# A change to a kernel

A Trainium2 kernel in Tile for eight cores. Each change is traced through the code before it is run; then its result is given, and at the end why.

## The inputs

From the reference program:

~~~python
kernel_name = 'mk_adaln_d1_jaxref_r8_531f03'
~~~

The reference program's inputs, by name, type and shape, before any split over the cores:

~~~text
L0_attn_x: bfloat16 [8, 512, 128]
L0_attn_ln1_g: bfloat16 [128]
L0_attn_ln1_b: bfloat16 [128]
L0_attn_ln2_g: bfloat16 [128]
L0_attn_ln2_b: bfloat16 [128]
L0_attn_att_time_mix: bfloat16 [1, 1, 128]
L0_attn_att_combined_mix: bfloat16 [1, 1, 128]
L0_attn_time_decay: bfloat16 [128]
L0_attn_time_first: bfloat16 [128]
L0_attn_Wk: bfloat16 [128, 128]
L0_attn_Wv: bfloat16 [128, 128]
L0_attn_Wr: bfloat16 [128, 128]
L0_attn_Wo: bfloat16 [128, 128]
L0_attn_ffn_time_mix: bfloat16 [1, 1, 128]
L0_attn_ffn_combined_mix: bfloat16 [1, 1, 128]
L0_attn_Fk: bfloat16 [512, 128]
L0_attn_Fv: bfloat16 [128, 512]
L0_attn_Fr: bfloat16 [128, 128]
L0_ffn_w_router: bfloat16 [16, 128]
L0_ffn_gate_up_proj: bfloat16 [16, 128, 512]
L0_ffn_down_proj: bfloat16 [16, 256, 128]
L0_ffn_w_gate: bfloat16 [256, 128]
L0_ffn_w_up: bfloat16 [256, 128]
L0_ffn_w_down: bfloat16 [128, 256]
L0_c: bfloat16 [8, 128]
L0_wmod: bfloat16 [128, 768]
~~~

## The kernel

This version passes the check below. Parts that the changes do not touch are left out, as marked.

~~~python
import math
import concourse.tile as tile
from concourse import bass, mybir
from concourse.replica_groups import get_cc_xor_peer_info
F32 = mybir.dt.float32
F32R = mybir.dt.float32r
BF16 = mybir.dt.bfloat16
F16 = mybir.dt.float16
I32 = mybir.dt.int32
ALU = mybir.AluOpType
AF = mybir.ActivationFunctionType
AX = mybir.AxisListType
EPS = 1e-5
C = 128
T = 512
E = 16
CAP = 64
NDYN = 7
NF = 3
NST = E * CAP
NSLOT = NST + NDYN * CAP
NFS = NST + NF * CAP
NG = NST // 128
NGF = (NF + 1) // 2
NR = NDYN - NF
NGR = (NR + 1) // 2
MAGIC = 1.5 * 2.0**23
LN2 = math.log(2.0)
SQC = math.sqrt(C)
SQA, SQB, POLYC = 0.9559076164043755, -1.4779526634378404, 0.72746245658983
class Piece:
    def __init__(self, k):
        self.k = k
        self.n0, self.t0, self.c0 = ((0, 258), (258, 512))[k][0], ((0, 258), (258, 512))[k][1], (3, 2)[k]
        self.w0 = (self.t0 - self.n0) // self.c0
        self.pit = self.w0 + self.w0 % 2
        self.m0, self.m1 = ((0, 257), (257, 512))[k]
        self.ch2 = (((0, 86), (86, 86), (172, 85)), ((257, 128), (385, 127)))[k]
        self.f0, self.f1 = ((0, 256), (256, 512))[k]
def input_shard_spec():
    ax = ("core_a", "core_b", "hbm")
    return {"L0_attn_x": (ax, None, None), "L0_c": (ax, None)}
def kernel(tc, ins, outs):
    _body(tc, ins, outs, None)
def _body(tc, ins, outs, dbg):
    nc = tc.nc
    V, S, G, PE = nc.vector, nc.scalar, nc.gpsimd, nc.tensor
    A, B = Piece(0), Piece(1)
    with (
        tc.tile_pool(name="const", bufs=1) as cp,
        tc.tile_pool(name="work", bufs=1) as wp,
        tc.tile_pool(name="psum", bufs=5, space=bass.MemoryType.PSUM) as pp,
        tc.tile_pool(name="psuml", bufs=2, space=bass.MemoryType.PSUM) as plp,
        tc.tile_pool(name="psumw", bufs=1, space=bass.MemoryType.PSUM) as pwp,
    ):
        def ps(name, dt=F32):
            w = 512 if dt == F32 else 1024
            return pp.tile([128, w], dt, name=name, tag="ps")
        def psl(name, dt=F32):
            w = 512 if dt == F32 else 1024
            return plp.tile([128, w], dt, name=name, tag="psl")
        def ld(t, src):
            nc.sync.dma_start(out=t, in_=src)
        def row(n):
            src = ins[n]
            return src[None, :] if len(src.shape) == 1 else src[:, :] if len(src.shape) == 2 else src[0]
        cc = wp.tile([128, 1], BF16, name="cc")
        ld(cc[:], ins["L0_c"].rearrange("o c -> c o"))
        wmod = wp.tile([128, 6 * C], BF16, name="wmod")
        ld(wmod[:, 0 : 2 * C], ins["L0_wmod"][:, 0 : 2 * C])
        xin = {}
        for p in (A, B):
            xin[p] = wp.tile([p.w0, p.c0, C], BF16, name=f"xin{p.k}")
            ld(xin[p][:], ins["L0_attn_x"][0, p.n0 : p.t0].rearrange("(p j) c -> p j c", j=p.c0))
        vecA = wp.tile([4, C], BF16, name="vecA")
        vecB = wp.tile([6, C], BF16, name="vecB")
        wraw = {}
        def ldw(n):
            wraw[n] = wp.tile([128, C], BF16, name="raw_" + n)
            ld(wraw[n][:], ins["L0_attn_" + n][:, :])
# ... lines 81 to 88 left out
        fk_raw = wp.tile([128, 4, C], BF16, name="fk_raw")
        ld(fk_raw[:], ins["L0_attn_Fk"].rearrange("(k p) c -> p k c", p=128))
        ldw("Fr")
        fv_raw = wp.tile([128, 512], BF16, name="fv_raw")
        ld(fv_raw[:], ins["L0_attn_Fv"][:, :])
        rt_raw = wp.tile([E, C], BF16, name="rt_raw")
        ld(rt_raw[:], ins["L0_ffn_w_router"][:, :])
        wg_raw = wp.tile([128, 2, C], BF16, name="wg_raw")
        wu_raw = wp.tile([128, 2, C], BF16, name="wu_raw")
        wd_raw = wp.tile([128, 256], BF16, name="wd_raw")
# ... lines 99 to 101 left out
        EW = wp.tile([128, E, 768], BF16, name="EW")
        EWd = wp.tile([128, NF, 768], BF16, name="EWd")
        for q in range(4):
            es = slice(q * 4, q * 4 + 4)
            ld(EW[:, es, 0:512], ins["L0_ffn_gate_up_proj"][es].rearrange("e h f -> h e f"))
        for q in range(2):
            es = slice(q * 8, q * 8 + 8)
            ld(EW[:, es, 512:768], ins["L0_ffn_down_proj"][es].rearrange("e (p k) c -> p e (k c)", k=2))
        def gu_w(t, e, g, k):
            return t[:, e, g * 256 : g * 256 + 256].rearrange("h (f k) -> h f k", k=2)[:, :, k]
        def dn_w(t, e, k):
            return t[:, e, 512 + k * C : 512 + k * C + C]
        ms = tc.manual_schedule()
        ms.__enter__()
        wtile = cp.tile([128, 512], BF16, name="wtile")
        pwarm = pwp.tile([128, 512], F32, name="pwarm")
        def warm(n, w=512):
            for _ in range(n):
                PE.matmul(pwarm[:, 0:w], lhsT=wtile[:, 0:128], rhs=wtile[:, 0:w], start=True, stop=True)
        idF = cp.tile([128, 128], F32, name="idF")
        idB = cp.tile([128, 128], BF16, name="idB")
        idH = cp.tile([128, 128], F16, name="idH")
        icen = cp.tile([128, 128], F32, name="icen")
        sm = cp.tile([128, 32], F32, name="sm")
        col = lambda i: sm[:, i : i + 1]
        mhalf = cp.tile([128, 4], F32, name="mhalf")
        cst = cp.tile([128, 3], F32, name="cst")
        lo = cp.tile([128, 2], F32, name="lo")
        ek = cp.tile([1, 132], F32, name="ek")
        scr = cp.tile([128, 2], F32, name="scr")
        V.memset(scr[:], 0.0)
        V.memset(idF[:], 1.0)
        V.memset(wtile[:], 0.0)
        warm(5)
        S.activation(out=scr[:, 1:2], in_=scr[:, 0:1], func=AF.Tanh)
        G.affine_select(out=idF[:], in_=idF[:], pattern=[[-1, 128]], base=0, channel_multiplier=1,
                        compare_op=ALU.is_equal, fill=0.0)
        V.memset(mhalf[:], -0.5)
# ... lines 140 to 147 left out
        V.memset(ek[:, 128:129], math.sqrt(C * EPS))
        V.tensor_scalar(out=icen[:], in0=idF[:], scalar1=-1.0 / C, scalar2=None, op0=ALU.add)
        V.tensor_copy(idB[:], idF[:])
        hc, ss1, rs0, rs1, st0, mv0, xn = {}, {}, {}, {}, {}, {}, {}
        for p in (A, B):
            hc[p] = wp.tile([128, p.c0, C + 1], F32, name=f"hc{p.k}")
            G.memset(hc[p][:, :, C : C + 1], math.sqrt(C * EPS))
            ss1[p] = wp.tile([p.w0, p.c0], F32, name=f"ss1{p.k}")
            rs0[p] = wp.tile([p.w0, p.c0], F32, name=f"rs0{p.k}")
            rs1[p] = wp.tile([p.w0, p.c0], F32, name=f"rs1{p.k}")
            st0[p] = wp.tile([p.w0, p.c0, 6], F32, name=f"st0{p.k}")
            mv0[p] = wp.tile([p.w0, p.c0, 2], F32, name=f"mv0{p.k}")
            xn[p] = wp.tile([p.w0, p.c0, C], F32, name=f"xn{p.k}")
        xl = wp.tile([128, T + 2], F32, name="xl")
        x2 = wp.tile([128, T + 2], F32, name="x2")
        aa = wp.tile([128, T + 1], F32, name="aa")
        bb = wp.tile([128, T + 1], F32, name="bb")
# ... lines 165 to 169 left out
        onesH = cp.tile([128, 128], F16, name="onesH")
        mneg = cp.tile([128, E], F32, name="mneg")
        cnt = wp.tile([128, E], F32, name="cnt")
        ovf = wp.tile([128, 1 + E], F32, name="ovf")
        iota_s = cp.tile([128, NSLOT], F16, name="iota_s")
        slot_id = cp.tile([128, NG + NGF + NGR], F32, name="slot_id")
        c14e = cp.tile([1, E], F32, name="c14e")
        bidx = cp.tile([1, NDYN], F32, name="bidx")
        ohp = wp.tile([128, 7 * E], BF16, name="ohp")
        ltri = cp.tile([128, 128], BF16, name="ltri")
        onesB = cp.tile([128, 128], BF16, name="onesB")
        e64 = cp.tile([128, 4, E], F32, name="e64")
        G.iota(iota_s[:], pattern=[[1, NSLOT]], base=0, channel_multiplier=0, allow_small_or_imprecise_dtypes=True)
        G.memset(ohp[:, 0 : 3 * E], 0.0)
        G.memset(onesB[:], 1.0)
        G.iota(e64[:], pattern=[[0, 4], [CAP, E]], base=0, channel_multiplier=0, allow_small_or_imprecise_dtypes=True)
        every = [wp.tile([128, 8, 2 * C], BF16, name=f"every{h}") for h in range(2)]
        for h in range(2):
            G.memset(every[h][:].bitcast(F32), 0.0)
        schl = cp.tile([128, 2], BF16, name="schl")
        scB = cp.tile([128, 2, 128], BF16, name="scB")
        S.activation(out=col(0), in_=cc[:], func=AF.Tanh, scale=0.5)
        V.scalar_tensor_tensor(out=col(1), in0=col(0), scalar=1.0, in1=cc[:], op0=ALU.add, op1=ALU.mult)
        V.tensor_scalar(out=schl[:, 0:1], in0=col(1), scalar1=0.5, scalar2=None, op0=ALU.mult)
        V.scalar_tensor_tensor(out=schl[:, 1:2], in0=col(1), scalar=0.5, in1=schl[:, 0:1], op0=ALU.mult, op1=ALU.subtract)
        def modcol(dst, blk):
            for h in range(2):
                PE.matmul(dst, lhsT=wmod[:, blk * C : blk * C + C], rhs=schl[:, h : h + 1], start=(h == 0), stop=(h == 1))
        def modrow(dst, lo_, hi_):
            for h in range(2):
                PE.matmul(dst, lhsT=scB[:, h, :], rhs=wmod[:, lo_:hi_], start=(h == 0), stop=(h == 1))
        gI = cp.tile([128, 128], F32, name="gI")
        M = cp.tile([128, C], F32, name="M")
        SA = cp.tile([128, C], F32, name="SA")
        xT = wp.tile([128, T], F32, name="xT")
        sqd = wp.tile([128, C + 1], F32, name="sqd")
        def xT_in(p):
            pxt = ps("pxt", BF16)
            for j in range(p.c0):
                PE.transpose(out=pxt[:, j * p.pit : j * p.pit + p.w0], in_=xin[p][:, j, :], identity=idB[0 : p.w0, 0 : p.w0])
            S.copy(out=xT[:, p.n0 : p.t0].rearrange("c (p j) -> c p j", j=p.c0),
                   in_=pxt[:, 0 : p.pit * p.c0].rearrange("c (j p) -> c p j", j=p.c0)[:, 0 : p.w0, :])
        def x_stats(p):
            for j in range(p.c0):
                V.bn_stats(out=st0[p][:, j, :], in_=xin[p][:, j, :])
            for j in range(p.c0):
                V.bn_aggr(out=mv0[p][:, j, :], in_=st0[p][:, j, :])
            V.tensor_scalar(out=rs0[p][:], in0=mv0[p][:, :, 1], scalar1=EPS, scalar2=None, op0=ALU.add)
            G.tensor_tensor(out=rs0[p][:], in0=rs0[p][:], in1=mhalf[0 : p.w0, 0 : p.c0], op=ALU.pow)
        pt0 = {}
        def ln01_mm(p):
            xv = xT[:, p.n0 : p.t0].rearrange("c (p j) -> c p j", j=p.c0)
            for j in range(p.c0):
                pt0[p, j] = ps("pt0")
                PE.matmul(pt0[p, j][0 : p.w0, 0:C], lhsT=xv[:, :, j], rhs=M[:], start=True, stop=True)
        def ln01_hc(p, j):
            V.scalar_tensor_tensor(out=hc[p][0 : p.w0, j, 0:C], in0=pt0[p, j][0 : p.w0, 0:C], scalar=rs0[p][:, j : j + 1],
                                   in1=SA[0 : p.w0, :], op0=ALU.mult, op1=ALU.add)
            S.activation(out=sqd[0 : p.w0, :], in_=hc[p][0 : p.w0, j, :], func=AF.Square, accum_out=ss1[p][:, j : j + 1])
        def ln01_rs(p, a, b):
            G.tensor_tensor(out=rs1[p][:, a:b], in0=ss1[p][:, a:b], in1=mhalf[0 : p.w0, 0 : b - a], op=ALU.pow)
        pxl = {}
        def s_xn(p, j):
            if j == 0:
                pxl[p] = ps("pxl")
            V.tensor_scalar(out=xn[p][:, j, :], in0=hc[p][0 : p.w0, j, 0:C], scalar1=rs1[p][:, j : j + 1], scalar2=None,
                            op0=ALU.mult)
            PE.transpose(out=pxl[p][:, j * p.w0 : (j + 1) * p.w0], in_=xn[p][:, j, :], identity=idF[0 : p.w0, 0 : p.w0])
        vc = cp.tile([128, 10], F32, name="vc")
        g1, b1, tm1, cm1, td, tf, g2, b2, tm2, cm2 = [vc[:, i : i + 1] for i in range(10)]
        def mixcoef(eng, al, be, tm, cm, tmp):
            eng.tensor_scalar(out=tmp, in0=tm, scalar1=-1.0, scalar2=1.0, op0=ALU.mult, op1=ALU.add)
            eng.tensor_tensor(out=al, in0=cm, in1=lo[:, 0:1], op=ALU.mult)
            eng.tensor_tensor(out=be, in0=cm, in1=lo[:, 1:2], op=ALU.mult)
            eng.tensor_tensor(out=al, in0=al, in1=tmp, op=ALU.add)
# ... lines 245 to 247 left out
        am0 = wp.tile([128, T], F32, name="am0")
        axm = wp.tile([128, T], F32, name="axm")
        fm0 = wp.tile([128, T], F32, name="fm0")
        fxm = wp.tile([128, T], F32, name="fxm")
        def s_mixa(p):
            def o(ap):
                return ap.rearrange("c (p j) -> c p j", j=p.c0)
            src = pxl[p][:, 0 : p.t0 - p.n0].rearrange("c (j p) -> c p j", j=p.c0)
            S.activation(out=o(xl[:, 1 + p.n0 : 1 + p.t0]), in_=src, func=AF.Identity, scale=g1s, bias=b1)
            if p is A:
                pass
            else:
                S.activation(out=o(am0[:, p.n0 : p.t0]), in_=src, func=AF.Identity, scale=g1t, bias=b1t)
        def s_mixb(xs_, m0, xm, al, be, a, b):
            V.scalar_tensor_tensor(out=m0[:, a:b], in0=xs_[:, a:b], scalar=al, in1=m0[:, a:b], op0=ALU.mult, op1=ALU.add)
            V.scalar_tensor_tensor(out=xm[:, a:b], in0=xs_[:, a + 2 : b + 2], scalar=be, in1=m0[:, a:b], op0=ALU.mult, op1=ALU.add)
        wT = cp.tile([128, 3, C], F32, name="wT")
        woT = cp.tile([128, C], F32, name="woT")
        kk = wp.tile([128, T], F32, name="kk")
        kv = wp.tile([128, T], F32, name="kv")
        th = wp.tile([128, T], F32, name="th")
        den = wp.tile([128, T], F32, name="den")
        r0 = wp.tile([128, T], F32, name="r0")
        num = wp.tile([128, T], F32, name="num")
        zz = wp.tile([128, T], F32, name="zz")
        pkvr = {}
        def kvr(p):
            a, b = p.m0, p.m1
            pkvr[p] = [ps("pk"), ps("pvv"), ps("pr")]
            for i, d in enumerate(pkvr[p]):
                PE.matmul(d[:, 0 : b - a], lhsT=wT[:, i, :], rhs=axm[:, a:b], start=True, stop=True)
        def k_exp(p):
            a, b = p.m0, p.m1
            S.activation(out=kk[:, a:b], in_=pkvr[p][0][:, 0 : b - a], func=AF.Relu, scale=-1.0, bias=cst[:, 2:3])
            S.activation(out=kk[:, a:b], in_=kk[:, a:b], func=AF.Exp, scale=-1.0, bias=cst[:, 2:3])
        def r_tanh(p):
            a, b = p.m0, p.m1
            S.activation(out=th[:, a:b], in_=pkvr[p][2][:, 0 : b - a], func=AF.Tanh, scale=0.5)
        def r_one(p):
            a, b = p.m0, p.m1
            G.tensor_scalar(out=th[:, a:b], in0=th[:, a:b], scalar1=1.0, scalar2=None, op0=ALU.add)
        def scan(dst, src, p):
            a, b = p.m0, p.m1
            V.tensor_tensor_scan(out=dst[:, a + 1 : b + 1], data0=ed.broadcast_to([128, b - a]), data1=src[:, a:b],
                                 initial=(0.0 if a == 0 else dst[:, a : a + 1]), op0=ALU.mult, op1=ALU.add)
        def t_kv(p):
            a, b = p.m0, p.m1
            V.tensor_tensor(out=kv[:, a:b], in0=kk[:, a:b], in1=pkvr[p][1][:, 0 : b - a], op=ALU.mult)
        def t_den(p):
            a, b = p.m0, p.m1
            scan(bb, kk, p)
            V.scalar_tensor_tensor(out=den[:, a:b], in0=kk[:, a:b], scalar=eu, in1=bb[:, a:b], op0=ALU.mult, op1=ALU.add)
            S.activation(out=r0[:, a:b], in_=den[:, a:b].bitcast(I32), func=AF.Exp, scale=-LN2 / 2.0**23, bias=cst[:, 0:1])
            G.tensor_tensor(out=th[:, a:b], in0=th[:, a:b], in1=r0[:, a:b], op=ALU.mult)
        def t_num(p):
            scan(aa, kv, p)
            t_num2(p)
        def t_num2(p):
            a, b = p.m0, p.m1
            V.scalar_tensor_tensor(out=num[:, a:b], in0=kv[:, a:b], scalar=eu, in1=aa[:, a:b], op0=ALU.mult, op1=ALU.add)
        def t_t(p):
            a, b = p.m0, p.m1
            V.tensor_tensor(out=den[:, a:b], in0=den[:, a:b], in1=r0[:, a:b], op=ALU.mult)
            S.activation(out=den[:, a:b], in_=den[:, a:b], func=AF.Square, scale=SQA, bias=cst[:, 1:2])
        def t_sr(p):
            a, b = p.m0, p.m1
            V.tensor_tensor(out=num[:, a:b], in0=num[:, a:b], in1=th[:, a:b], op=ALU.mult)
        def t_z(p):
            a, b = p.m0, p.m1
            V.scalar_tensor_tensor(out=zz[:, a:b], in0=den[:, a:b], scalar=POLYC, in1=num[:, a:b], op0=ALU.add, op1=ALU.mult)
        ss2, rs2, px1, xn2, px2 = {}, {}, {}, {}, {}
        for p in (A, B):
            nch = len(p.ch2)
            ss2[p] = wp.tile([128, nch], F32, name=f"ss2{p.k}")
            rs2[p] = wp.tile([128, nch], F32, name=f"rs2{p.k}")
            xn2[p] = wp.tile([128, nch, C], F32, name=f"xn2{p.k}")
        def s_wo_a(p, js, pxb1=None):
            for j in js:
                s, n = p.ch2[j]
                t = pxb1 if (p, j) == (B, 1) else ps("px1")
                px1.setdefault(p, []).append(t)
                if (p, j) != (B, 1):
                    V.memset(t[0:n, C : C + 1], math.sqrt(C * EPS))
                PE.matmul(t[0:n, 0:C], lhsT=xl[:, 1 + s : 1 + s + n], rhs=icen[:], start=True, stop=False)
        def s_wo_b(p, js):
            for j in js:
                s, n = p.ch2[j]
                t = px1[p][j]
                PE.matmul(t[0:n, 0:C], lhsT=zz[:, s : s + n], rhs=woT[:], start=False, stop=True)
                S.activation(out=sqd[0:n, :], in_=t[0:n, 0 : C + 1], func=AF.Square, accum_out=ss2[p][0:n, j : j + 1])
        def s_rs2(p, a, b):
            G.tensor_tensor(out=rs2[p][:, a:b], in0=ss2[p][:, a:b], in1=mhalf[:, 0 : b - a], op=ALU.pow)
        def s_n2(p):
            px2[p] = ps("px2")
            for j, (s, n) in enumerate(p.ch2):
                if j % 2:
                    S.activation(out=xn2[p][0:n, j, :], in_=px1[p][j][0:n, 0:C], func=AF.Copy, scale=rs2[p][0:n, j : j + 1])
                else:
                    V.tensor_scalar(out=xn2[p][0:n, j, :], in0=px1[p][j][0:n, 0:C], scalar1=rs2[p][0:n, j : j + 1], scalar2=None,
                                    op0=ALU.mult)
                PE.transpose(out=px2[p][:, s - p.m0 : s - p.m0 + n], in_=xn2[p][0:n, j, :], identity=idF[0:n, 0:n])
        def s_x2(p):
            w = p.m1 - p.m0
            S.activation(out=x2[:, 1 + p.m0 : 1 + p.m1], in_=px2[p][:, 0:w], func=AF.Identity, scale=g2s, bias=b2)
        def s_fm0(p):
            V.tensor_scalar(out=fm0[:, p.m0 : p.m1], in0=x2[:, 1 + p.m0 : 1 + p.m1], scalar1=tm2, scalar2=None, op0=ALU.mult)
        def s_xm2(p):
            a, b = p.f0, p.f1
            s_mixb(x2, fm0, fxm, al2, be2, a, b)
            S.copy(out=fxh[:, a:b], in_=fxm[:, a:b])
        def s_fxl(p):
            a, b = p.f0, p.f1
            V.tensor_tensor(out=fxl[:, a:b], in0=fxm[:, a:b], in1=fxh[:, a:b], op=ALU.subtract)
        fkT = cp.tile([128, 4, C], BF16, name="fkT")
        fvT = cp.tile([128, 4, C], F32, name="fvT")
        frT = cp.tile([128, C], BF16, name="frT")
        fxh = wp.tile([128, T], BF16, name="fxh")
        fxl = wp.tile([128, T], BF16, name="fxl")
        gah, cb1 = col(22), col(23)
        kf = wp.tile([128, 4, T], F32, name="kf")
        th2 = wp.tile([128, T], F32, name="th2")
        xg = wp.tile([128, T], F32, name="xg")
        qq = wp.tile([128, T], F32, name="qq")
        xo = wp.tile([128, T], F32, name="xo")
        pfk = {}
        def fk_mm(p, k, h):
            a, b = p.f0, p.f1
            if h == 0:
                pfk[p, k] = ps("pfk")
            PE.matmul(pfk[p, k][:, 0 : b - a], lhsT=fkT[:, k, :] if k < 4 else frT[:], rhs=(fxh, fxl)[h][:, a:b],
                      start=(h == 0), stop=(h == 1))
        def fk_relu(p, k):
            a, b = p.f0, p.f1
            S.activation(out=kf[:, k, a:b], in_=pfk[p, k][:, 0 : b - a], func=AF.Relu)
        def fk_sq(eng, p, k):
            a, b = p.f0, p.f1
            eng.tensor_tensor(out=kf[:, k, a:b], in0=kf[:, k, a:b], in1=kf[:, k, a:b], op=ALU.mult)
        def fk2(p, k):
            for h in range(2):
                fk_mm(p, k, h)
                fk_mm(p, k + 1, h)
        def fr_mm(p):
            fk_mm(p, 4, 0)
            fk_mm(p, 4, 1)
        def fr_tanh(p):
            a, b = p.f0, p.f1
            S.activation(out=th2[:, a:b], in_=pfk[p, 4][:, 0 : b - a], func=AF.Tanh, scale=0.5)
        def s_xg(p):
            a, b = p.f0, p.f1
            V.scalar_tensor_tensor(out=xg[:, a:b], in0=x2[:, 1 + a : 1 + b], scalar=ga, in1=xT[:, a:b], op0=ALU.mult, op1=ALU.add)
        pkv = {}
        def fv(p, k):
            a, b = p.f0, p.f1
            if k == 0:
                pkv[p] = ps("pkv")
            PE.matmul(pkv[p][:, 0 : b - a], lhsT=fvT[:, k, :], rhs=kf[:, k, a:b], start=(k == 0), stop=(k == 3))
        def s_q(p):
            a, b = p.f0, p.f1
            V.scalar_tensor_tensor(out=qq[:, a:b], in0=th2[:, a:b], scalar=1.0, in1=pkv[p][:, 0 : b - a], op0=ALU.add, op1=ALU.mult)
        def s_xo(p):
            a, b = p.f0, p.f1
            V.scalar_tensor_tensor(out=xo[:, a:b], in0=qq[:, a:b], scalar=gah, in1=xg[:, a:b], op0=ALU.mult, op1=ALU.add)
        rall = cp.tile([128, C + E], F32, name="rall")
        rallg = cp.tile([128, C + E], F32, name="rallg")
        KE = cp.tile([128, E], F32, name="KE")
        CB = cp.tile([128, C], F32, name="CB")
        SB = cp.tile([128, C], BF16, name="SB")
        GB = cp.tile([128, 2, C], BF16, name="GB")
        gag = cp.tile([128, 2], F32, name="gag")
        ga = gag[:, 0:1]
        mr = cp.tile([128, 256], F32, name="mr")
        mc = cp.tile([128, 4], F32, name="mc")
        ss3 = wp.tile([128, 4], F32, name="ss3")
        rs3 = wp.tile([128, 4], F32, name="rs3")
        hb = wp.tile([128, 4, C], BF16, name="hb")
        hb0 = wp.tile([128, 4, C], F32, name="hb0")
        lg = wp.tile([128, 4, E], F32, name="lg")
        mx = wp.tile([128, 4], F32, name="mx")
        score = wp.tile([128, 4], F32, name="score")
        oh = ohp[:, 3 * E :].rearrange("p (j e) -> p j e", j=4)
        xoT = wp.tile([128, 4, C], F32, name="xoT")
        hT = wp.tile([128, T], BF16, name="hT")
        regs = {}
        def s_reg_a(p):
            for i in range(2):
                regs[2 * p.k + i] = ps("reg3")
                V.memset(regs[2 * p.k + i][:, E + C : E + C + 1], math.sqrt(C * EPS))
        def reg(j, src, wt, start, stop):
            sv = src[:, (j // 2) * 256 : (j // 2) * 256 + 256].rearrange("c (p i) -> c p i", i=2)[:, :, j % 2]
            PE.matmul(regs[j][:, 0 : C + E], lhsT=sv, rhs=wt[:], start=start, stop=stop)
            if stop:
                S.activation(out=sqd[:, :], in_=regs[j][:, E : E + C + 1], func=AF.Square, accum_out=ss3[:, j : j + 1])
        def s_rs3(p):
            js = slice(2 * p.k, 2 * p.k + 2)
            G.tensor_tensor(out=rs3[:, js], in0=ss3[:, js], in1=mhalf[:, 0:2], op=ALU.pow)
        def s_lg(p):
            for i in range(2):
                j = 2 * p.k + i
                V.scalar_tensor_tensor(out=lg[:, j, :], in0=regs[j][:, 0:E], scalar=rs3[:, j : j + 1], in1=KE[:],
                                       op0=ALU.mult, op1=ALU.add)
        def s_hb0(p):
            for i in range(2):
                j = 2 * p.k + i
                S.activation(out=hb0[:, j, :], in_=regs[j][:, E : E + C], func=AF.Copy, scale=rs3[:, j : j + 1])
        def s_hb1(p):
            js = slice(2 * p.k, 2 * p.k + 2)
            G.tensor_tensor(out=hb0[:, js, :], in0=hb0[:, js, :], in1=CB[:].unsqueeze(1).broadcast_to([128, 2, C]), op=ALU.mult)
            G.tensor_tensor(out=hb[:, js, :], in0=hb0[:, js, :], in1=SB[:].unsqueeze(1).broadcast_to([128, 2, C]), op=ALU.add)
        def s_hT(p):
            pht = ps("pht", BF16)
            for i in range(2):
                PE.transpose(out=pht[:, i * 128 : i * 128 + 128], in_=hb[:, 2 * p.k + i, :], identity=idB[:])
            S.copy(out=hT[:, p.f0 : p.f1], in_=pht[:, 0:256])
        def s_xoT():
            pxo = ps("pxo")
            for p in (A, B):
                xov = xo[:, p.f0 : p.f1].rearrange("c (p i) -> c p i", i=2)
                for i in range(2):
                    j = 2 * p.k + i
                    PE.transpose(out=pxo[:, j * C : j * C + C], in_=xov[:, :, i], identity=idF[:])
            S.copy(out=xoT[:], in_=pxo[:].rearrange("p (i c) -> p i c", i=4))
        def clamp_gate(eng, out, g, w, name):
            m = cp.tile([128, w], F32, name=name + "m")
            a = cp.tile([128, w], F32, name=name + "a")
            eng.tensor_scalar(out=m[:], in0=g, scalar1=0.0, scalar2=2.0, op0=ALU.is_ge, op1=ALU.mult)
            eng.tensor_scalar(out=m[:], in0=m[:], scalar1=-1.0, scalar2=None, op0=ALU.add)
            eng.tensor_tensor(out=a[:], in0=g, in1=m[:], op=ALU.mult)
            eng.tensor_scalar(out=a[:], in0=a[:], scalar1=0.25, scalar2=None, op0=ALU.max)
            eng.tensor_tensor(out=out, in0=a[:], in1=m[:], op=ALU.mult)
        hms = wp.tile([128, 2, T], BF16, name="hms")
        sgm = {}
        def s_shared(p):
            pgs, pus = ps("pgs"), (ps("pus") if p is A else pwarm)
            for t, d in ((0, pgs), (2, pus)):
                for k in range(2):
                    PE.matmul(d[:, k * 256 : k * 256 + 256], lhsT=gudT[:, t + k, :], rhs=hT[:, p.f0 : p.f1], start=True, stop=True)
            sg = wp.tile([128, T], BF16, name="sgs", bufs=2)
            S.activation(out=sg[:], in_=pgs[:], func=AF.Silu)
            sgm[p] = (sg, wp.tile([128, T], BF16, name="su", bufs=2), pus)
        def s_su(p):
            S.copy(out=sgm[p][1][:], in_=sgm[p][2][:])
        def s_hms(eng, p):
            sg, su, _ = sgm[p]
            eng.tensor_tensor(out=hms[:, :, p.f0 : p.f1], in0=sg[:].rearrange("p (k t) -> p k t", k=2),
                            in1=su[:].rearrange("p (k t) -> p k t", k=2), op=ALU.mult)
        pca = ps("pca")
        modcol(pca[:, 0:1], 1)
        V.tensor_copy(scB[:], schl[:].unsqueeze(2).broadcast_to([128, 2, 128]))
        V.tensor_scalar(out=col(2), in0=pca[:, 0:1], scalar1=1.0, scalar2=None, op0=ALU.add)
        V.tensor_scalar(out=gI[:], in0=icen[:], scalar1=col(2), scalar2=None, op0=ALU.mult)
# ... lines 498 to 506 left out
        V.tensor_scalar(out=col(4), in0=col(3), scalar1=1.0 / C, scalar2=None, op0=ALU.mult)
        V.tensor_scalar(out=SA[:], in0=SA[:], scalar1=col(4), scalar2=None, op0=ALU.subtract)
# ... lines 509 to 519 left out
        ys = wp.tile([128, NG + NGF, C], BF16, name="ys")
        pva = ps("pva", BF16)
        PE.transpose(out=pva[:, 0:4], in_=vecA[:], identity=idB[0:4, 0:4])
        for j in range(2):
            ln01_hc(B, j)
        ln01_rs(B, 0, 2)
        V.tensor_copy(vc[:, 0:4], pva[:, 0:4])
        V.tensor_scalar(out=g1s, in0=g1, scalar1=SQC, scalar2=None, op0=ALU.mult)
# ... lines 528 to 530 left out
        for i, n in enumerate(["Wk", "Wv", "Wr"]):
            PE.transpose(out=pw[:, i * C : i * C + C], in_=wraw[n][:], identity=idB[:])
        s_xn(A, 1)
        s_xn(A, 2)
        mixcoef(V, al1, be1, tm1, cm1, col(12))
        V.tensor_tensor(out=b1t, in0=b1, in1=tm1, op=ALU.mult)
        V.tensor_tensor(out=g1t, in0=g1s, in1=tm1, op=ALU.mult)
# ... lines 538 to 541 left out
        pvb = ps("pvb", BF16)
        PE.transpose(out=pvb[:, 0:6], in_=vecB[:], identity=idB[0:6, 0:6])
        PE.transpose(out=pvb[:, 16 : 16 + C], in_=wraw["Wo"][:], identity=idB[:])
        warm(4)
        V.tensor_scalar(out=am0[:, A.n0 : A.t0], in0=xl[:, 1 + A.n0 : 1 + A.t0], scalar1=tm1, scalar2=None, op0=ALU.mult)
        s_mixb(xl, am0, axm, al1, be1, A.m0, A.m1)
        s_mixa(B)
        G.memset(ltri[:], 1.0)
        G.affine_select(out=ltri[:], in_=ltri[:], pattern=[[1, 128]], base=0, channel_multiplier=-1,
                        compare_op=ALU.is_gt, fill=0.0)
        G.tensor_copy(idH[:], idB[:])
        G.memset(onesH[:], 1.0)
        G.memset(mneg[:], -(MAGIC + 1.0))
        G.memset(ovf[:, 0:1], MAGIC + 1.0)
# ... lines 556 to 565 left out
        dEu = cp.tile([128, 128], F32, name="dEu")
        G.tensor_scalar(out=dEu[:], in0=idF[:], scalar1=eu, scalar2=None, op0=ALU.mult)
        k_exp(A)
        s_mixb(xl, am0, axm, al1, be1, B.m0, B.m1)
# ... lines 570 to 578 left out
        def num_kv(p):
            a, b = p.m0, p.m1
            pnum[p] = ps("pnum")
            PE.matmul(pnum[p][:, 0 : b - a], lhsT=dEu[:], rhs=kv[:, a:b], start=True, stop=False)
        def num_aa(p):
            a, b = p.m0, p.m1
            PE.matmul(pnum[p][:, 0 : b - a], lhsT=idF[:], rhs=aa[:, a:b], start=False, stop=True)
        def t_den(p):
            a, b = p.m0, p.m1
            V.scalar_tensor_tensor(out=den[:, a:b], in0=kk[:, a:b], scalar=eu, in1=bb[:, a:b], op0=ALU.mult, op1=ALU.add)
        def t_r0(p):
            a, b = p.m0, p.m1
            S.activation(out=r0[:, a:b], in_=den[:, a:b].bitcast(I32), func=AF.Exp, scale=-LN2 / 2.0**23, bias=cst[:, 0:1])
            G.tensor_tensor(out=th[:, a:b], in0=th[:, a:b], in1=r0[:, a:b], op=ALU.mult)
        def t_t(p):
            a, b = p.m0, p.m1
            V.tensor_tensor(out=den[:, a:b], in0=den[:, a:b], in1=r0[:, a:b], op=ALU.mult)
            S.activation(out=den[:, a:b], in_=den[:, a:b], func=AF.Square, scale=SQA, bias=cst[:, 1:2])
        def t_sr(p):
            a, b = p.m0, p.m1
            V.tensor_tensor(out=num[:, a:b], in0=th[:, a:b], in1=pnum[p][:, 0 : b - a], op=ALU.mult)
# ... lines 600 to 603 left out
        V.tensor_scalar(out=col(19), in0=col(18), scalar1=1.0 / C, scalar2=None, op0=ALU.mult)
        G.tensor_scalar(out=woT[:], in0=woT[:], scalar1=col(19), scalar2=None, op0=ALU.subtract)
        G.tensor_scalar(out=g2s, in0=g2, scalar1=SQC, scalar2=None, op0=ALU.mult)
# ... lines 607 to 612 left out
        wrB = cp.tile([128, E], BF16, name="wrB")
        wrs = cp.tile([128, E], F32, name="wrs")
        sbc = cp.tile([128, 2, 128], BF16, name="sbc")
        sbhl = cp.tile([128, 2], BF16, name="sbhl")
        gudT = cp.tile([128, 6, C], BF16, name="gudT")
# ... lines 618 to 620 left out
        for i, blk in enumerate((2, 5, 3, 4)):
            modcol(psm[:, i : i + 1], blk)
        PE.transpose(out=prt[:, 0:E], in_=rt_raw[:], identity=idB[0:E, 0:E])
        pfr = psm[:, 320:384].bitcast(BF16)
        num_kv(B)
# ... lines 626 to 636 left out
        G.tensor_scalar(out=cb1, in0=mc[:, 3:4], scalar1=1.0, scalar2=None, op0=ALU.add)
        G.tensor_scalar(out=wrs[:], in0=wrB[:], scalar1=cb1, scalar2=SQC, op0=ALU.mult, op1=ALU.mult)
        G.tensor_copy(sbhl[:, 0:1], mc[:, 2:3])
        G.tensor_tensor(out=sbhl[:, 1:2], in0=mc[:, 2:3], in1=sbhl[:, 0:1], op=ALU.subtract)
# ... lines 641 to 646 left out
        PE.transpose(out=pfr[:, 0:C], in_=wraw["Fr"][:], identity=idB[:])
        t_sr(B)
        def xn2_on(eng, p, j):
            n = p.ch2[j][1]
            if eng is S:
                S.activation(out=xn2[p][0:n, j, :], in_=px1[p][j][0:n, 0:C], func=AF.Copy, scale=rs2[p][0:n, j : j + 1])
            else:
                V.tensor_scalar(out=xn2[p][0:n, j, :], in0=px1[p][j][0:n, 0:C], scalar1=rs2[p][0:n, j : j + 1], scalar2=None,
                                op0=ALU.mult)
        def px2_t(p, j):
            s, n = p.ch2[j]
            PE.transpose(out=px2[p][:, s - p.m0 : s - p.m0 + n], in_=xn2[p][0:n, j, :], identity=idF[0:n, 0:n])
# ... lines 659 to 679 left out
        G.tensor_scalar(out=CB[:], in0=mr[:, 128:256], scalar1=1.0, scalar2=SQC, op0=ALU.add, op1=ALU.mult)
        clamp_gate(G, gag[:], mc[:, 0:2], 2, "ga")
        G.tensor_scalar(out=gah, in0=ga, scalar1=0.5, scalar2=None, op0=ALU.mult)
# ... lines 683 to 717 left out
        def scale_dn(eng, e0, e1):
            for e in range(e0, e1):
                eng.tensor_tensor(out=EW[:, e, 512:768], in0=EW[:, e, 512:768], in1=GB[:].rearrange("p k c -> p (k c)"), op=ALU.mult)
# ... lines 721 to 737 left out
        V.tensor_scalar(out=rallg[:], in0=rall[:], scalar1=gah, scalar2=None, op0=ALU.mult)
# ... lines 739 to 763 left out
        V.tensor_tensor(out=EW[:, 8:12, 512:768], in0=EW[:, 8:12, 512:768], in1=GB[:].rearrange("p k c -> p (k c)").unsqueeze(1).broadcast_to([128, 4, 256]), op=ALU.mult)
# ... lines 765 to 767 left out
        V.tensor_tensor(out=EW[:, 12:16, 512:768], in0=EW[:, 12:16, 512:768], in1=GB[:].rearrange("p k c -> p (k c)").unsqueeze(1).broadcast_to([128, 4, 256]), op=ALU.mult)
# ... lines 769 to 771 left out
        V.tensor_reduce(out=mx[:], in_=lg[:], axis=AX.X, op=ALU.max)
        V.tensor_tensor(out=oh[:], in0=lg[:], in1=mx[:].unsqueeze(2).broadcast_to([128, 4, E]), op=ALU.is_equal)
# ... lines 774 to 782 left out
        G.tensor_scalar(out=score[:], in0=score[:], scalar1=0.5, scalar2=0.5, op0=ALU.mult, op1=ALU.add)
# ... lines 784 to 788 left out
        V.tensor_scalar(out=cnt[:], in0=pcnt[:, 0:E], scalar1=CAP / 2 + 0.5, scalar2=CAP / 2 + 0.5, op0=ALU.max, op1=ALU.subtract)
        ohge = wp.tile([128, 4, E], F32, name="ohge")
        rk = wp.tile([128, 4, E], F32, name="rk")
        rkr = wp.tile([128, 4], F32, name="rkr")
        V.scalar_tensor_tensor(out=ohge[:], in0=pcu, scalar=float(CAP), in1=oh, op0=ALU.is_ge, op1=ALU.mult)
        V.tensor_scalar(out=ovf[:, 1 : 1 + E], in0=cnt[:], scalar1=1.0 / CAP, scalar2=MAGIC, op0=ALU.mult, op1=ALU.add)
        V.tensor_tensor(out=rk[:], in0=pcu, in1=e64[:], op=ALU.add)
        dd = wp.tile([128, E], F32, name="dd")
        V.tensor_tensor_scan(out=dd[:], data0=mneg[:], data1=ovf[:, 0:E], initial=float(E - 1), op0=ALU.add, op1=ALU.add)
        V.tensor_tensor(out=rk[:], in0=rk[:], in1=oh, op=ALU.mult)
        inc = wp.tile([1, E], F32, name="inc")
        inc0 = wp.tile([1, E], F32, name="inc0")
        ebc = wp.tile([1, NDYN, E - 1], F32, name="ebc")
        ebf = wp.tile([1, NDYN + 1], F32, name="ebf")
        ebi = wp.tile([1, NDYN + 1], I32, name="ebi")
        G.tensor_scalar(out=inc0[:], in0=ovf[0:1, 1 : 1 + E], scalar1=-(MAGIC + 1.0), scalar2=None, op0=ALU.add)
        G.tensor_tensor(out=inc0[:], in0=inc0[:], in1=c14e[:], op=ALU.add)
        G.tensor_tensor(out=inc[:], in0=dd[0:1, :], in1=inc0[:], op=ALU.add)
        G.tensor_copy(ebf[:, NDYN : NDYN + 1], inc[:, E - 1 : E])
        V.tensor_tensor(out=ohge[:], in0=ohge[:], in1=dd[:].unsqueeze(1).broadcast_to([128, 4, E]), op=ALU.mult)
        V.tensor_reduce(out=rkr[:], in_=rk[:], axis=AX.X, op=ALU.add)
        dest = wp.tile([128, 4], F32, name="dest")
        V.tensor_reduce(out=dest[:], in_=ohge[:], axis=AX.X, op=ALU.add)
        V.scalar_tensor_tensor(out=dest[:], in0=dest[:], scalar=float(CAP), in1=rkr[:], op0=ALU.mult, op1=ALU.add)
        Ps = wp.tile([128, 4, NFS], BF16, name="Ps")
        PT = wp.tile([128, NG + NGF, T], BF16, name="PT")
        def s_Ps(j):
            V.tensor_scalar(out=Ps[:, j, :], in0=iota_s[:, 0:NFS], scalar1=dest[:, j : j + 1], scalar2=score[:, j : j + 1],
                            op0=ALU.is_equal, op1=ALU.mult)
        def s_PT(eng, g, a, b, src):
            eng.tensor_scalar(out=PT[:, g, a:b], in0=src, scalar1=slot_id[:, g : g + 1], scalar2=None, op0=ALU.is_equal)
        xs = wp.tile([128, NFS], BF16, name="xs")
        d16 = wp.tile([128, 4], F16, name="d16")
        db = wp.tile([128, T], F16, name="db")
        hm = wp.tile([128, 2, NFS], BF16, name="hm")
        def s_gu(r, k):
            nb, wt, e0 = (8, EW, r * 8) if r < 2 else (NF, EWd, 0)
            w = nb * CAP
            base = r * 512
            pgg, puu = ps("pgg"), ps("puu")
            for t, pt in ((0, pgg), (1, puu)):
                for b in range(nb):
                    PE.matmul(pt[:, b * CAP : b * CAP + CAP], lhsT=gu_w(wt, e0 + b, t, k),
                              rhs=xs[:, base + b * CAP : base + b * CAP + CAP], start=True, stop=True)
            sge = wp.tile([128, 512], BF16, name="sge", bufs=2)
            S.activation(out=sge[:, 0:w], in_=pgg[:, 0:w], func=AF.Silu)
            V.tensor_tensor(out=hm[:, k, base : base + w], in0=sge[:, 0:w], in1=puu[:, 0:w], op=ALU.mult)
        pys = {}
        def s_dn(r):
            nb, wt, e0 = (8, EW, r * 8) if r < 2 else (NF, EWd, 0)
            py = ps("py")
            base = r * 512
            for b in range(nb):
                o = py[(b % 2) * 64 : (b % 2) * 64 + 64, (b // 2) * C : (b // 2) * C + C]
                for k in range(2):
                    PE.matmul(o, lhsT=hm[:, k, base + b * CAP : base + b * CAP + CAP], rhs=dn_w(wt, e0 + b, k),
                              start=(k == 0), stop=(k == 1))
            if nb % 2:
                PE.matmul(py[64:128, (nb // 2) * C : (nb // 2) * C + C], lhsT=wtile[:, 0:64], rhs=wtile[:, 0:C], start=True, stop=True)
            nf = (nb + 1) // 2
            pys[r] = (py, nf)
        def s_ys(r):
            py, nf = pys[r]
            S.copy(out=ys[:, r * 4 : r * 4 + nf, :], in_=py[:, 0 : nf * C].rearrange("p (a c) -> p a c", a=nf))
        pout = {}
        def s_comb(j, gs, first, last):
            if first:
                pout[j] = psl("pout") if j < 2 else pwarm if j == 2 else ps("pout")
                for k in range(2):
                    PE.matmul(pout[j][:, 0:C], lhsT=hms[:, k, j * 128 : j * 128 + 128], rhs=gudT[:, 4 + k, :], start=(k == 0), stop=False)
            for i, g in enumerate(gs):
                PE.matmul(pout[j][:, 0:C], lhsT=PT[:, g, j * 128 : j * 128 + 128], rhs=ys[:, g, :], start=False,
                          stop=(last and i == len(gs) - 1))
        V.tensor_copy(d16[:], dest[:])
        pdb = ps("pdb")
        for j in range(4):
            PE.matmul(pdb[:, j * 128 : j * 128 + 128], lhsT=d16[:, j : j + 1].broadcast_to([128, 128]), rhs=idH[:], start=True, stop=True)
        s_hT(B)
        pxs = [psl("pxs0"), psl("pxs1"), ps("pxd")]
        def s_disp(j):
            s_Ps(j)
            for r, (a, b) in enumerate(((0, 512), (512, 1024), (1024, NFS))):
                PE.matmul(pxs[r][:, 0 : b - a], lhsT=hb[:, j, :], rhs=Ps[:, j, a:b], start=(j == 0), stop=(j == 3))
        S.copy(out=db[:], in_=pdb[:])
        s_hms(G, A)
        G.tensor_tensor(out=gudT[:, 4:6, :], in0=gudT[:, 4:6, :], in1=GB[:], op=ALU.mult)
        s_disp(0)
        s_disp(1)
        V.tensor_tensor(out=ebc[:], in0=inc[:, 0 : E - 1].unsqueeze(1).broadcast_to([1, NDYN, E - 1]),
                        in1=bidx[:].unsqueeze(2).broadcast_to([1, NDYN, E - 1]), op=ALU.is_le)
        s_disp(2)
        V.tensor_reduce(out=ebf[:, 0:NDYN], in_=ebc[:], axis=AX.X, op=ALU.add)
        s_disp(3)
        V.tensor_copy(ebi[:], ebf[:])
        ld_ev = nc.values_load_multi_w_load_instructions(
            ebi[0:1, 0:NF], engines=[mybir.EngineType.SP], min_val=0, max_val=E - 1,
            skip_runtime_bounds_check_because="block experts are clamped to the expert range")
        ld_ev = ld_ev[-1] if isinstance(ld_ev, tuple) else ld_ev
        for b in range(NF):
            nc.sync.dma_start(out=EWd[:, b, :], in_=EW[:, bass.ds(ld_ev[b], 1), :].rearrange("p o f -> p (o f)"))
        S.copy(out=xs[:, 0:512], in_=pxs[0][:])
        s_shared(B)
# ... lines 891 to 896 left out
        V.tensor_copy(xs[:, NST:NFS], pxs[2][:, 0 : NFS - NST])
        for g in (3, 4):
            s_PT(V, g, 0, T, db[:])
        ot = [wp.tile([128, 2 * C], BF16, name=f"ot{h}") for h in range(2)]
        s_gu(0, 0)
        s_gu(0, 1)
        s_su(B)
# ... lines 904 to 913 left out
        with tc.If(tot[0] > NF):
            ev = nc.values_load_multi_w_load_instructions(
                ebi[0:1, NF:NDYN], engines=[mybir.EngineType.PE], min_val=0, max_val=E - 1,
                skip_runtime_bounds_check_because="block experts are clamped to the expert range")
            ev = ev[-1] if isinstance(ev, tuple) else ev
            wr = NR * CAP
            Pr = wp.tile([128, 4, wr], BF16, name="Pr")
            xr = wp.tile([128, wr], BF16, name="xr")
            hr = wp.tile([128, 2, wr], BF16, name="hr")
            yr = wp.tile([128, NGR, C], BF16, name="yr")
            PTr = wp.tile([128, NGR, T], BF16, name="PTr")
            sgr = wp.tile([128, wr], BF16, name="sgr")
# ... lines 926 to 929 left out
            for j in range(4):
                PE.matmul(pxr[:, 0:wr], lhsT=hb[:, j, :], rhs=Pr[:, j, :], start=(j == 0), stop=(j == 3))
            S.copy(out=xr[:], in_=pxr[:, 0:wr])
            for k in range(2):
                pgr, pur = pwarm[:, 0:wr], pwarm[:, 256 : 256 + wr]
                for t, pt in ((0, pgr), (1, pur)):
                    for b in range(NR):
                        PE.matmul(pt[:, b * CAP : b * CAP + CAP],
                                  lhsT=EW[:, bass.ds(ev[b], 1), t * 256 : t * 256 + 256].rearrange("h o (f k) -> h (o f) k", k=2)[:, :, k],
                                  rhs=xr[:, b * CAP : b * CAP + CAP], start=True, stop=True)
                S.activation(out=sgr[:], in_=pgr[:, 0:wr], func=AF.Silu)
                V.tensor_tensor(out=hr[:, k, :], in0=sgr[:], in1=pur[:, 0:wr], op=ALU.mult)
            for par in range(2):
                bs = list(range(par, NR, 2))
                pyr = pwarm
                for q, b in enumerate(bs):
                    for k in range(2):
                        PE.matmul(pyr[0:CAP, q * C : q * C + C], lhsT=hr[:, k, b * CAP : b * CAP + CAP],
                                  rhs=EW[:, bass.ds(ev[b], 1), 512 + k * C : 512 + k * C + C].rearrange("p o c -> p (o c)"),
                                  start=(k == 0), stop=(k == 1))
                S.copy(out=yr[par * 64 : par * 64 + 64, 0 : len(bs), :],
                       in_=pyr[0:CAP, 0 : len(bs) * C].rearrange("p (a c) -> p a c", c=C))
            assert NR % 2 == 0
            for g in range(NGR):
                V.tensor_scalar(out=PTr[:, g, :], in0=db[:], scalar1=slot_id[:, NG + NGF + g : NG + NGF + g + 1], scalar2=None,
                                op0=ALU.is_equal)
            for j in range(4):
                por = pwarm
                for g in range(NGR):
                    PE.matmul(por[:, 0:C], lhsT=PTr[:, g, j * 128 : j * 128 + 128], rhs=yr[:, g, :], start=(g == 0), stop=(g == NGR - 1))
                V.tensor_tensor(out=xoT[:, j, :], in0=xoT[:, j, :], in1=por[:, 0:C], op=ALU.add)
        s_dn(0)
        s_comb(0, [], True, False)
        s_comb(1, [], True, False)
        s_gu(2, 0)
        s_ys(0)
        s_gu(2, 1)
        s_PT(V, 6, 0, T, db[:])
        s_dn(1)
        s_ys(1)
        s_comb(2, [], True, False)
        s_comb(3, [], True, False)
        s_dn(2)
        s_ys(2)
        for j in range(4):
            s_comb(j, range(NG + NGF), False, True)
            h, i = j // 2, j % 2
            V.tensor_tensor(out=ot[h][:, i * C : i * C + C], in0=pout[j][:, 0:C], in1=xoT[:, j, :], op=ALU.add)
        ms.__exit__(None, None, None)
        if dbg is not None:
            dbg(locals())
            return
        with tc.collective(replica_groups=[list(range(8))], shared_outs=[every[0][:], every[1][:]], sems=2) as ccx:
            for arm in tc.SwitchCoreId([mybir.EngineType.Pool]):
                r = arm.logical % 8
                if r:
                    to = get_cc_xor_peer_info(arm.logical, r, node_id_4=arm.node_id_4)
                    for j in range(4):
                        h, cs = j // 2, slice((j % 2) * C, (j % 2) * C + C)
                        ccx.remote_dma(every[h][:, r, cs], ot[h][:, cs], remote_sem=ccx.sems[h], pid=to.peer_pid,
                                       routing_id=to.peer_routing_id, dma_engine_mask=to.peer_dma_mask)
                else:
                    ccx.wait_entry_barrier(synchronizes=[every[0][:], every[1][:]])
                    for h in range(2):
                        inc = 0
                        for q in range(1, 8):
                            inc += 2 * get_cc_xor_peer_info(arm.logical ^ q, q, node_id_4=arm.node_id_4).peer_dma_mask.bit_count()
                        ccx.wait_inc(ccx.sems[h], inc, acquire=[every[h][:]])
        for h in range(2):
            ov = outs[0][:, h * 256 : h * 256 + 256, :].rearrange("r (p j) c -> p r (j c)", j=2)
            nc.scalar.dma_start(out=ov[:, 0, :], in_=ot[h][:])
            nc.sync.dma_start(out=ov[:, 1:8, :], in_=every[h][:, 1:8, :])
~~~

## The check

Each version is built for the chip and then run in the instruction-level simulator with its race detector on. The run must end, and the outputs must be finite and agree with the reference within bounds. A version can fail by a data race, a semaphore race, a deadlock, NaN or inf, wrong values, a read of memory that it has not written, or a refusal by the build. The simulator fills memory that was never written with NaN and refuses most reads of bytes that still belong to an earlier tile. Tile gives a tile its slot at its first write; tiles of one tag take their slots in the order in which the code first writes them, while other ready work may be reordered; a deadlock over slots is found when the kernel is built.

## Change 1, to the kernel above

~~~diff
--- before.py
+++ after.py
@@ -183,9 +183,9 @@
         G.memset(ohp[:, 0 : 3 * E], 0.0)
         G.memset(onesB[:], 1.0)
         G.iota(e64[:], pattern=[[0, 4], [CAP, E]], base=0, channel_multiplier=0, allow_small_or_imprecise_dtypes=True)
-        every = [wp.tile([128, 8, 2 * C], BF16, name=f"every{h}") for h in range(2)]
-        for h in range(2):
-            G.memset(every[h][:].bitcast(F32), 0.0)
+        every = [wp.tile([64, 8, 2 * C], BF16, name=f"every{j}") for j in range(4)]
+        for j in range(4):
+            G.memset(every[j][:].bitcast(F32), 0.0)
         schl = cp.tile([128, 2], BF16, name="schl")
         scB = cp.tile([128, 2, 128], BF16, name="scB")
         S.activation(out=col(0), in_=cc[:], func=AF.Tanh, scale=0.5)
@@ -433,7 +433,7 @@
                 regs[2 * p.k + i] = ps("reg3")
                 V.memset(regs[2 * p.k + i][:, E + C : E + C + 1], math.sqrt(C * EPS))
         def reg(j, src, wt, start, stop):
-            sv = src[:, (j // 2) * 256 : (j // 2) * 256 + 256].rearrange("c (p i) -> c p i", i=2)[:, :, j % 2]
+            sv = src[:, j * 128 : j * 128 + 128].rearrange("c (q t) -> c t q", t=2)
             PE.matmul(regs[j][:, 0 : C + E], lhsT=sv, rhs=wt[:], start=start, stop=stop)
             if stop:
                 S.activation(out=sqd[:, :], in_=regs[j][:, E : E + C + 1], func=AF.Square, accum_out=ss3[:, j : j + 1])
@@ -460,11 +460,8 @@
             S.copy(out=hT[:, p.f0 : p.f1], in_=pht[:, 0:256])
         def s_xoT():
             pxo = ps("pxo")
-            for p in (A, B):
-                xov = xo[:, p.f0 : p.f1].rearrange("c (p i) -> c p i", i=2)
-                for i in range(2):
-                    j = 2 * p.k + i
-                    PE.transpose(out=pxo[:, j * C : j * C + C], in_=xov[:, :, i], identity=idF[:])
+            for j in range(4):
+                PE.transpose(out=pxo[:, j * C : j * C + C], in_=xo[:, j * 128 : j * 128 + 128].rearrange("c (q t) -> c t q", t=2), identity=idF[:])
             S.copy(out=xoT[:], in_=pxo[:].rearrange("p (i c) -> p i c", i=4))
         def clamp_gate(eng, out, g, w, name):
             m = cp.tile([128, w], F32, name=name + "m")
@@ -897,7 +894,7 @@
         V.tensor_copy(xs[:, NST:NFS], pxs[2][:, 0 : NFS - NST])
         for g in (3, 4):
             s_PT(V, g, 0, T, db[:])
-        ot = [wp.tile([128, 2 * C], BF16, name=f"ot{h}") for h in range(2)]
+        ot = [wp.tile([128, C], BF16, name=f"ot{j}") for j in range(4)]
         s_gu(0, 0)
         s_gu(0, 1)
         s_su(B)
@@ -959,10 +956,10 @@
                     PE.matmul(por[:, 0:C], lhsT=PTr[:, g, j * 128 : j * 128 + 128], rhs=yr[:, g, :], start=(g == 0), stop=(g == NGR - 1))
                 V.tensor_tensor(out=xoT[:, j, :], in0=xoT[:, j, :], in1=por[:, 0:C], op=ALU.add)
         s_dn(0)
+        s_ys(0)
         s_comb(0, [], True, False)
         s_comb(1, [], True, False)
         s_gu(2, 0)
-        s_ys(0)
         s_gu(2, 1)
         s_PT(V, 6, 0, T, db[:])
         s_dn(1)
@@ -973,29 +970,33 @@
         s_ys(2)
         for j in range(4):
             s_comb(j, range(NG + NGF), False, True)
-            h, i = j // 2, j % 2
-            V.tensor_tensor(out=ot[h][:, i * C : i * C + C], in0=pout[j][:, 0:C], in1=xoT[:, j, :], op=ALU.add)
+            V.tensor_tensor(out=ot[j][:], in0=pout[j][:, 0:C], in1=xoT[:, j, :], op=ALU.add)
         ms.__exit__(None, None, None)
         if dbg is not None:
             dbg(locals())
             return
-        with tc.collective(replica_groups=[list(range(8))], shared_outs=[every[0][:], every[1][:]], sems=2) as ccx:
+        def send(arm, r, j, sem):
+            to = get_cc_xor_peer_info(arm.logical ^ (arm.logical % 8) ^ r, r, node_id_4=arm.node_id_4)
+            return bass.RemoteDMATransfer(
+                dma_engine_mask=to.peer_dma_mask,
+                pieces=[([ot[j][t * 64 : t * 64 + 64, :]],
+                         [bass.Dst(every[j][:, r, t * C : t * C + C], rid=to.peer_routing_id, pnc=to.peer_pid, write_sem=sem.sem)])
+                        for t in range(2)])
+        with tc.collective(replica_groups=[list(range(8))], shared_outs=[e[:] for e in every], sems=4) as ccx:
             for arm in tc.SwitchCoreId([mybir.EngineType.Pool]):
                 r = arm.logical % 8
                 if r:
-                    to = get_cc_xor_peer_info(arm.logical, r, node_id_4=arm.node_id_4)
                     for j in range(4):
-                        h, cs = j // 2, slice((j % 2) * C, (j % 2) * C + C)
-                        ccx.remote_dma(every[h][:, r, cs], ot[h][:, cs], remote_sem=ccx.sems[h], pid=to.peer_pid,
-                                       routing_id=to.peer_routing_id, dma_engine_mask=to.peer_dma_mask)
+                        ccx.remote_dma_fused([send(arm, r, j, ccx.sems[j])])
                 else:
-                    ccx.wait_entry_barrier(synchronizes=[every[0][:], every[1][:]])
-                    for h in range(2):
+                    ccx.wait_entry_barrier(synchronizes=[e[:] for e in every])
+                    for j in range(4):
                         inc = 0
                         for q in range(1, 8):
-                            inc += 2 * get_cc_xor_peer_info(arm.logical ^ q, q, node_id_4=arm.node_id_4).peer_dma_mask.bit_count()
-                        ccx.wait_inc(ccx.sems[h], inc, acquire=[every[h][:]])
-        for h in range(2):
-            ov = outs[0][:, h * 256 : h * 256 + 256, :].rearrange("r (p j) c -> p r (j c)", j=2)
-            nc.scalar.dma_start(out=ov[:, 0, :], in_=ot[h][:])
-            nc.sync.dma_start(out=ov[:, 1:8, :], in_=every[h][:, 1:8, :])
+                            x = send(arm, q, j, ccx.sems[j])
+                            inc += len(x.incremented) * x.dma_engine_mask.bit_count()
+                        ccx.wait_inc(ccx.sems[j], inc, acquire=[every[j][:]])
+        for j in range(4):
+            rows = outs[0][:, j * 128 : j * 128 + 128, :]
+            nc.scalar.dma_start(out=rows[0].rearrange("(q t) c -> t q c", t=2), in_=ot[j][:])
+            nc.sync.dma_start(out=rows.rearrange("r (q t) c -> q r (t c)", t=2)[:, 1:8, :], in_=every[j][:, 1:8, :])
~~~

### Trace

1. The hunks in order.
 - `every`: two tiles `[128, 8, 256]` become four `[64, 8, 256]` BF16, each memset on GpSimd.
 - `reg`: the stationary view `sv` becomes `[128, 2, 64]` over 128 adjacent tokens.
 - `s_xoT`: the transposes read the same kind of view of `xo`.
 - `ot`: two `[128, 256]` become four `[128, 128]`.
 - `s_ys(0)` moves up to directly after `s_dn(0)`.
 - The tail: the final add writes `ot[j]`; sends become `remote_dma_fused` with two pieces; there are four semaphores; the output DMAs run per j.

2. Space. One old `every` took 8·256·2 = 4096 bytes per partition, and two took 8192. A 64-row tile still reserves the same bytes on every partition, so four take 16384. `ot` stays at 4·256 = 1024 bytes. Growth is 8 KiB. The largest tile is `EW`, 16·768·2 = 24576 bytes; `Ps` is 4·1216·2 = 9728; the many `[128, 512]` F32 tiles are 2 KiB each. The printed tiles stay under the roughly 208 KiB limit. This closes.

3. Token order through `reg`. Formerly j=1, p=5 meant token 2·5+1 = 11. Now p = t·64+q means token j·128+2q+t. First: j=0, p=0 is token 0. Middle: j=1, p=69 (t=1, q=5) is 128+10+1 = 139. Last: j=3, p=127 is 384+126+1 = 511. Each token occurs once. Could half A now need columns of half B? For A, j is 0 and 1, covering 0..255, which equals `p.f0:p.f1` = (0, 256). Half B covers 256..511. Producers by half still suffice.

4. Does another consumer keep the old order? `hb[:, j, :]` is transposed into `hT` columns j·128+p, `hms` follows `hT`, and `s_comb` reads `hms[:, k, j*128 : j*128+128]`. `dest`, `score` and `db` are indexed by (p, j) as well, and `pdb` puts dest at column j·128+p, so `PT` follows. Routing ranks change with the order, but a slot is only a place: the combine reads the same `dest` that dispatch wrote, and blocks beyond the base capacity take the overflow. `xoT` is permuted by the same view. `pout[j]` and `xoT[:, j, :]` therefore name the same token on each partition. The permutation agrees everywhere printed; the middle lines of the router are left out.

5. Legality of the view. `src[:, j*128 : ...].rearrange("c (q t) -> c t q", t=2)` has dim 0 of 128 partitions and free dims [1, 2] and [2, 64]. The Trainium skill's SBUF page says partitions come from dim 0 alone and later dims are element steps along the row, which this respects; steps and counts fit an operand. The number of stationary columns is 2·64 = 128, matching the 128 output partitions, and the result for `reg` is 144 columns in one bank. In `s_xoT`, `in_` is `[128, 2, 64]` and `out` is `[128, 128]`. Would the builder compare ranks instead of sizes? No printed line decides it; the machine operand itself is well formed. Residual build risk remains.

6. `s_ys(0)` moved. It reads `py` in `S.copy(out=ys[:, r * 4 : r * 4 + nf, :], in_=py[...])`, nf = 4, written by `s_dn(0)` just before. ScalarE now does this copy before the Silu of `s_gu(2, 0)`. TensorE needs no later ScalarE work to finish `s_dn(0)`, so the copy's wait is met. Slots: `py`, then pgg/puu twice, makes five "ps" tiles, with `py` freed no later than before. `s_comb(0)` and `s_comb(1)` use "psl", whose former tenants `pxs0` and `pxs1` are read into `xs` before. No cycle arises.

7. `ot` writes. Each `ot[j][:]` is a full `[128, 128]` bf16 SBUF write from one PSUM input and one SBUF input, made before any send. All 128 rows exist before the pieces t=0 (rows 0..63) and t=1 (rows 64..127) are read.

8. Peer arithmetic. In a sender, base = logical − r, so `arm.logical ^ (arm.logical % 8) ^ r` returns arm.logical; for logical 5, 5^5^5 = 5. In the receiver, logical % 8 is 0, so it gives base^q, as the former `arm.logical ^ q` did. Destination, routing id and mask are unchanged.

9. Semaphore counts. Could the wait be off? Sender r issues for each j one transfer of two pieces, both naming `ccx.sems[j]`. The receiver constructs the same transfer and adds `len(x.incremented) * x.dma_engine_mask.bit_count()` for q = 1..7. The count comes from the transfer object, so whether two pieces yield one or two increments, it moves with it. Each j has its own semaphore, and the wait is the total of seven senders, so no partial set can satisfy it early. `sems=4` matches indices 0..3.

10. Remote bytes. Piece t writes `every[j][0:64, r, t*128 : t*128+128]`; for r=7, t=1 that is columns 128..255 of row 7, in bounds. Pieces and senders are disjoint. The memsets against arriving writes: `wait_entry_barrier(synchronizes=[e[:] for e in every])` names all four, as does `shared_outs`. `acquire=[every[j][:]]` precedes the store's read on the receiver; other cores read their own memset zeros, so nothing is unwritten.

11. Output stores. `rows.rearrange("r (q t) c -> q r (t c)", t=2)[:, 1:8, :]` is `[64, 7, 256]`; `every[j][:, 1:8, :]` is the same shape, and (q, r, t·128+c) lands at token 2q+t, agreeing with step 3. The local store writes `rows[0]` as `[2, 64, 128]` from `[128, 128]`. Flat order is t, q, c on one side and p = t·64+q, c on the other: element for element equal, 16384 each. The SBUF side steps partitions only in dim 0. Rank differs between the sides, so acceptance rests on the builder comparing element order; the Trainium skill does not say. Ranges r=0 and r=1..7 are disjoint in DRAM, so no race.

12. Weighing. No order, count, bound or value fault was found. The riskiest new access is the two-piece remote write into `every[j]`, closed by the wait whose count is taken from `x.incremented`. What remains is a possible build refusal for the unequal ranks in steps 5 and 11 or the fused transfer's form. The forecast is a pass, with refusal as the alternative.

Verdict before the run: it passes the check (chance of passing: 71 in 100).

### Result

The version was refused by the build.

~~~text
AssertionError: matmul: the stationary operand (lhsT) lowers to [[512, 128], [1, 2], [2, 64]], which must be a [K, M] pattern with exactly one free dimension (got 3 dims including the partition dim); slice or rearrange lhsT so its free dims merge (the compiler back end: "RHS AP can only have one free dimension")
~~~

## Trying a fix

The message refuses a stationary operand: [512, 128] is 128 partitions of a 512-column tile, [1, 2] is t and [2, 64] is q. The new view `"c (q t) -> c t q"` steps 0, 2, ..., 126 and then 1, 3, ..., so its two free dims cannot merge; the old `[:, :, j % 2]` had one dim, [2, 128]. `reg` passes it as `lhsT`, and `s_xoT` gives a transpose the same kind of view of `xo`. Step 5 called the operand well formed, which is wrong. A repair that leaves the two pieces and the output stores as they are must keep token 2q+t on partition t·64+q of `ot`, since they rest on it. Slicing one t leaves [2, 64]; its 64 results go to output partitions t·64 to t·64+63. Both places can take this split.

~~~diff
--- before.py
+++ after.py
@@ -435,5 +435,6 @@
         def reg(j, src, wt, start, stop):
             sv = src[:, j * 128 : j * 128 + 128].rearrange("c (q t) -> c t q", t=2)
-            PE.matmul(regs[j][:, 0 : C + E], lhsT=sv, rhs=wt[:], start=start, stop=stop)
+            for t in range(2):
+                PE.matmul(regs[j][t * 64 : t * 64 + 64, 0 : C + E], lhsT=sv[:, t, :], rhs=wt[:], start=start, stop=stop)
             if stop:
                 S.activation(out=sqd[:, :], in_=regs[j][:, E : E + C + 1], func=AF.Square, accum_out=ss3[:, j : j + 1])
@@ -462,5 +463,7 @@
             pxo = ps("pxo")
             for j in range(4):
-                PE.transpose(out=pxo[:, j * C : j * C + C], in_=xo[:, j * 128 : j * 128 + 128].rearrange("c (q t) -> c t q", t=2), identity=idF[:])
+                xov = xo[:, j * 128 : j * 128 + 128].rearrange("c (q t) -> c t q", t=2)
+                for t in range(2):
+                    PE.transpose(out=pxo[t * 64 : t * 64 + 64, j * C : j * C + C], in_=xov[:, t, :], identity=idF[:])
             S.copy(out=xoT[:], in_=pxo[:].rearrange("p (i c) -> p i c", i=4))
         def clamp_gate(eng, out, g, w, name):
~~~

Each stationary operand now has the single free dim [2, 64]. The two outputs cover partitions 0 to 63 and 64 to 127, whole quadrants, so the `start` of one half clears no bits of the other, and `s_dn` already writes such halves. No tile or slot is added. The new risk is an fp32 transpose that starts at partition 64. Refusals that the first fault may have hidden are the local store's unequal ranks and the fused transfer's form. A pass is more likely than not. Chance of passing: 72 in 100.

The patched version was refused by the build.

~~~text
(Matmult: I-740)Source Kernel "test_kernel:timed_kernel"File "kernel.py",line 467 [INTERNAL_ERROR] [NCC_IBIR151] PSUM partition on transpose matrix multiplication outputs must be 0, got partition 64 instead! - Please open a support ticket at https:/issues/new. You may also be able to obtain more information using the 'XLA_IR_DEBUG' and 'XLA_HLO_DEBUG' environment variables.
~~~

### A second try, on top of the first

The run shows that the first fault is gone: no stationary operand is refused now, and the message is a new one, brought in by the first patch. NCC_IBIR151 wants a transpose's PSUM output to start at partition 0 and got partition 64. That is `out=pxo[t * 64 : t * 64 + 64, ...]` in `s_xoT` at t=1; the other printed transposes write from partition 0, and `reg` uses a plain matmul, which the message does not name. `s_dn` likewise writes plain matmuls at partition 64. A repair can put tokens 2q+1 on partitions 64 to 127 without transpose mode. A matmul with the `xov` slice as `lhsT` and `idF` as `rhs` computes `lhsT.T @ idF`, the same transposed values, with 64 output partitions and 128 columns.

~~~diff
--- before.py
+++ after.py
@@ -465,5 +465,5 @@
                 xov = xo[:, j * 128 : j * 128 + 128].rearrange("c (q t) -> c t q", t=2)
                 for t in range(2):
-                    PE.transpose(out=pxo[t * 64 : t * 64 + 64, j * C : j * C + C], in_=xov[:, t, :], identity=idF[:])
+                    PE.matmul(pxo[t * 64 : t * 64 + 64, j * C : j * C + C], lhsT=xov[:, t, :], rhs=idF[:], start=True, stop=True)
             S.copy(out=xoT[:], in_=pxo[:].rearrange("p (i c) -> p i c", i=4))
         def clamp_gate(eng, out, g, w, name):
~~~

The only transpose whose output began at partition 64 is now a plain matmul, as in `s_dn`, and `num_aa` already multiplies fp32 data by `idF`. Each of the eight matmuls has `start=True` and its own columns and rows, so nothing accumulates and cleared bits do no harm. The off-diagonal products are zeros for finite `xo`. What remains is a later refusal, or a run-time fault in the fused sends or the stores, which no run has reached yet. Chance of passing: 82 in 100.

The patched version passed the check.

The pass confirms that two 64-column stationary slices and plain matmuls against `idF` are accepted and give agreeing values; it does not test either hunk alone, and the patched version was not run on a chip. The patch cures the fault for the check. The token order, the two pieces and the stores all stay. It gives up the single matmul per call in `reg` and the transpose instruction in `s_xoT`. No other printed place needs mending. The first message names no line, and the calls of `reg` are left out. That the transpose in `s_xoT` also needed the split was inferred from its computing `in.T @ identity`; no run shows it alone.

## Why change 1 failed

One rule refused the change and another refused the first try; both come from the messages. Without `perf_mode=DoubleRow`, a stationary operand must have exactly one free dimension after merging: the view's outer step would have to be 2·64 = 128 to merge, and it is 1. As the second message puts it for the line that the first try wrote, the transpose's PSUM output must start at partition 0. Before the change, `[:, :, j % 2]` kept one free dimension and each transpose filled all 128 partitions.

On a chip. The build refuses this version, so no program exists and nothing reaches a chip.

The trace in hindsight. Step 5 went wrong. It found that "steps and counts fit an operand" and that "the machine operand itself is well formed", on the partition rule alone. It assumed that any operand may have several free dimensions, and asked only whether the ranks of `in_` and `out` would be compared. That `reg` passes the view as `lhsT` was in the code; the limit on that operand came with the message.

Step 12 kept refusal as the alternative, but for "the unequal ranks" or the form of the fused transfer. The patched version keeps the output stores of step 11 and the two-piece sends of steps 9 and 10, and passes, so neither was a fault. The token arithmetic of steps 3 and 4 holds for the patched version too.

To carry over. When a rearranged view becomes a matmul's `lhsT` (without `perf_mode=DoubleRow`), or the input of a TensorE transpose, write out its step and count pairs and check that the free dimensions merge into one. If they do not, split the instruction, and check the start partition of each new output: a plain matmul may write from partition 64 here, while the build refused the transpose that did.
